# A change to a kernel

A Trainium2 kernel in raw Bass. Each change is traced through the code before it is run; then its result is given, and at the end why.

## The inputs

The reference program's inputs, by name, type and shape:

~~~text
L0_attn_x: float32 [16, 256, 128]
L0_attn_qkv_w: float32 [128, 384]
L0_attn_qkv_b: float32 [384]
L0_attn_out_w: float32 [128, 128]
L0_attn_out_b: float32 [128]
L0_attn_g_attn: float32 [128]
L0_attn_b_attn: float32 [128]
L0_attn_g1: float32 [128]
L0_attn_b1: float32 [128]
L0_attn_g2: float32 [128]
L0_attn_b2: float32 [128]
L0_attn_w_ctx: float32 [128, 128]
L0_attn_w_x: float32 [128, 128]
L0_attn_b_inl: float32 [128]
L0_attn_ff_w1: float32 [128, 512]
L0_attn_ff_b1: float32 [512]
L0_attn_ff_w2: float32 [512, 128]
L0_attn_ff_b2: float32 [128]
L0_ffn_up: float32 [8, 256, 128]
L0_ffn_gate: float32 [8, 256, 128]
L0_ffn_down: float32 [8, 128, 256]
L0_ffn_router: float32 [8, 128]
L0_ffn_w_up_s: float32 [256, 128]
L0_ffn_w_gate_s: float32 [256, 128]
L0_ffn_w_down_s: float32 [128, 256]
L0_c: float32 [16, 128]
L0_wmod: float32 [128, 768]
L1_attn_Wp: float32 [128, 40]
L1_attn_bp: float32 [40]
L1_attn_Wv: float32 [128, 128]
L1_attn_Wo: float32 [128, 128]
L1_ffn_router_w: float32 [128, 8]
L1_ffn_up_w: float32 [7, 128, 512]
L1_ffn_gate_w: float32 [7, 128, 512]
L1_ffn_down_w: float32 [7, 512, 128]
L1_ffn_shared_up_w: float32 [128, 512]
L1_ffn_shared_gate_w: float32 [128, 512]
L1_ffn_shared_down_w: float32 [512, 128]
L1_c: float32 [16, 128]
L1_wmod: float32 [128, 768]
~~~

## The kernel

This version passes the check below. Parts that the changes do not touch are left out, as marked.

~~~python
import concourse.bass as bass
from concourse import mybir
from contextlib import ExitStack
FP32 = mybir.dt.float32
BF16 = mybir.dt.bfloat16
ALU = mybir.AluOpType
ACT = mybir.ActivationFunctionType
AX_X = mybir.AxisListType.X
P = 128
BATCH, SEQ, D = 16, 256, 128
TOK = BATCH * SEQ
CH = 512
NCH = TOK // CH
BPC = CH // SEQ
HEADS0, HD0 = 16, 8
HEADS1, HD1, DEPTH = 8, 16, 5
LEAVES = 2 ** DEPTH
FF = 512
STEPS, DT = 8, 0.1
EPS = 1e-5
# ... lines 21 to 28 left out
def adaln_kernel(nc, a):
    ctx = ExitStack()
    with ctx:
        def sb(name, shape, dt=FP32):
            return ctx.enter_context(nc.sbuf_tensor(name, shape, dt))
        def sem(name):
            return ctx.enter_context(nc.semaphore(name))
        X = sb("X", [P, TOK])
        H = sb("H", [P, TILES * ROW])
        N = sb("N", [P, TOK])
        ATT = sb("ATT", [P, TOK])
        XS = sb("XS", [P, TOK])
        V = N
        ident = sb("ident", [P, P])
        identb = sb("identb", [P, P], BF16)
        center = sb("center", [P, P])
        meanm = sb("meanm", [P, P])
        maskqk = sb("maskqk", [P, P], BF16)
        maskkq = sb("maskkq", [P, P], BF16)
        qmask = sb("qmask", [P, 4])
        prefix = sb("prefix", [P, P])
        before = sb("before", [P, P])
# ... lines 51 to 56 left out
        wqkv = sb("wqkv", [P, 3 * D])
# ... lines 58 to 65 left out
        vb = sb("vb", [P, 2, D])
# ... lines 67 to 73 left out
        wp = sb("wp", [P, HEADS1 * DEPTH])
        bp = sb("bp", [P, 2, HEADS1 * DEPTH])
# ... lines 76 to 82 stand in the diff
        down0 = sb("down0", [P, E0 + 1, HID0 // P, D])
        rw0 = sb("rw0", [P, 8])
        up1 = H[:, 0:(E1 + 1) * HID1].rearrange("p (e h) -> p e h", e=E1 + 1)
        gate1 = ATT[:, 0:(E1 + 1) * HID1].rearrange("p (e h) -> p e h", e=E1 + 1)
        down1 = XS[:, 0:(E1 + 1) * HID1].rearrange("p (e j d) -> p e j d", e=E1 + 1, d=D)
        rw1 = sb("rw1", [P, 8])
# ... lines 89 to 100 stand in the diff
        pw = sb("pw", [P, 2, 4, 3 * P])
        zb = sb("zb", [P, 2 * HEADS1 * DEPTH])
        ez = sb("ez", [P, 2 * HEADS1 * DEPTH])
        pq = sb("pq", [P, 2 * HEADS1, DEPTH, 2])
        levels = [None, None] + [sb(f"level{d}", [P, 2 * HEADS1, 2 ** d]) for d in range(2, DEPTH + 1)]
# ... lines 106 to 112 stand in the diff
        small = sb("small", [P, 8, 40])
        pos = sb("pos", [P, TILES], mybir.dt.int32)
# ... lines 115 to 117 left out
        rows = [H[:, :].rearrange("p (t c) -> p t c", c=ROW), region[:, 0:TILES * ROW].rearrange("p (t c) -> p t c", c=ROW)]
        sorted_rows = [nc.dram_tensor(f"sorted_rows{l}", (SLOTS * P, ROW), FP32) for l in range(2)]
        token_rows = [nc.dram_tensor(f"token_rows{l}", (TOK + SLOTS * P, D), FP32) for l in range(2)]
        PS = ctx.enter_context(nc.psum_tensor("PS", [P, 8, CH], FP32))
        C_QB, C_KB, C_OUTB, C_GA, C_BA, C_G1, C_B1, C_G2, C_B2, C_INL, C_FB2 = range(11)
        def col(n):
# ... lines 124 to 138 stand in the diff
            "staged", "xt", "xt_sb", "logits", "logits_sb", "exp", "onehot", "counts", "step", "pos",
            "fill", "dispatched", "s_up", "s_silu", "s_hidden", "s_sum", "s_x",
            "xk", "xf", "up", "silu", "hidden", "ht", "hf", "down", "y", "back", "x")} for l in range(2)]
        for l in range(2):
            RS[l]["load"] = [sem(f"r{l}_load{n}") for n in range(RING)]
            RS[l]["sent"] = [sem(f"r{l}_sent{n}") for n in range(RING)]
            RS[l]["rows"] = [sem(f"r{l}_rows{n}") for n in range(2)]
        st_out = sem("st_out")
        va_ones = sem("va_ones")
# ... lines 148 to 153 stand in the diff
        LNO = 4
        LD_M0 = 11 * 16
# ... lines 156 to 159 left out
        @block.sync
        def _(sp):
            for dst, src in ((cT, a["cT"]), (wmod, a["wmod"]), (cols, a["cols"]), (center, a["center"]),
                             (meanm, a["meanm"])):
                sp.dma_start(dst[...], src).then_inc(ld_c, 16)
            for t in range(4):
# ... lines 166 to 172 stand in the diff
            for dst, src in ((down0, a["down0"]), (rw0, a["rw0"]),
# ... lines 174 to 186 stand in the diff
            for dst, src in ((gate1, a["gate1"]), (down1, a["down1"])):
                sp.dma_start(dst, src).then_inc(ld_m1, 16)
            def tiles(l):
                q = RS[l]
                sp.wait_ge(q["dispatched"], 16 * TILES)
                def load(i, off):
                    k, r = i * RING + off, off % RING
                    if off >= RING:
                        sp.wait_ge(q["xk"], k - RING + 1)
                        sp.wait_ge(q["y"], k - RING + 1)
                        sp.wait_ge(q["sent"][r], (i + off // RING) * 16)
                    sp.dma_start(slot_in[:, r, :], sorted_rows[l][bass.ds(k * P, P), :]).then_inc(q["load"][r], 16)
# ... lines 199 to 226 left out
        def _(pe):
# ... lines 228 to 245 left out
            pe.wait_ge(mod_silu, 1)
# ... lines 247 to 251 left out
            last.then_inc(mod_ps, 1)
            pe.wait_ge(ld_x, 64)
            pe.wait_ge(credit, 2)
            ln(LN_MODA0, X)
# ... lines 256 to 353 stand in the diff
            pe.wait_ge(ld_b, 80)
            pe.wait_ge(i_w, 1)
            for q in range(STEPS * NCH):
                half, n, k = q // (4 * STEPS), q // 4 % STEPS, q % 4
                s = slice((4 * half + k) * CH, (4 * half + k + 1) * CH)
                if n == 0:
                    if half:
                        pe.wait_ge(i_u, q - 3)
                    nc.tensor.matmul(PS[:, k, :], wctx[:, :], ATT[:, s], start=True, stop=False)
                    nc.tensor.matmul(PS[:, k, :], wxs[:, :], XS[:, s], start=False, stop=True).then_inc(i_p, 1)
                else:
                    pe.wait_ge(i_v, q - 3)
                    nc.tensor.matmul(PS[:, k, :], wxs[:, :], V[:, s], start=False, stop=True,
                                     skip_group_check=True).then_inc(i_p, 1)
            pe.wait_ge(i_h, NCH)
            ln(LN_G2, H)
            pe.wait_ge(ln_out, LNO + 32)
# ... lines 371 to 383 left out
            def moe(c):
# ... lines 385 to 490 left out
                with pe.Fori(0, NCH // 2) as i:
                    for k in range(2):
# ... lines 493 to 495 left out
                        for n in range(4):
                            last = nc.tensor.transpose(PS[:, k, n * P:(n + 1) * P], sqb[:, k, n * P:(n + 1) * P], ident[:, :])
# ... lines 498 to 500 left out
            pe.wait_ge(ln_out, LNO + 40)
            pe.wait_ge(ld_m0, LD_M0)
            moe(MOE[0])
# ... lines 504 to 510 stand in the diff
                for n in range(2):
                    x = N[:, b * SEQ + n * P:b * SEQ + (n + 1) * P]
                    nc.tensor.matmul(PS[:, 4, n * 40:(n + 1) * 40], x, wp[:, :], start=True, stop=True)
                    last = nc.tensor.matmul(PS[:, 4, (1 + n) * D:(2 + n) * D], x, wv1[:, :], start=True, stop=True)
                last.then_inc(b_zv, 1)
            def transpose_leaves(b):
                pe.wait_ge(b_lv, b + 1)
                if b:
                    pe.wait_ge(b_lw, b)
# ... lines 520 to 524 left out
                last.then_inc(b_lt, 1)
            def prefix_sums(b):
                pe.wait_ge(b_lf, b + 1)
                nc.tensor.matmul(PS[:, 5, :], prefix[:, :], lf[:, b % 2, :, :].rearrange("p g t -> p (g t)"),
                                 start=True, stop=True).then_inc(b_w, 1)
            def score_wave(b, g):
                w = 2 * b + g
                par = b % 2
# ... lines 533 to 535 left out
                mask = maskkq[:, :].rearrange("p (o q) -> p o q", o=1).to_broadcast([P, 2, P])
# ... lines 537 to 549 left out
            def weigh_wave(b, g):
# ... lines 551 to 557 left out
                for first in range(2):
                    for k in range(2):
                        for u in (first, 2 + first):
                            half = 64 * (u // 2)
# ... lines 562 to 596 left out
        def _(act):
# ... lines 598 to 604 left out
            nc.scalar.activation(sc[:, :, :], cT[:, :, :], ACT.Silu).then_inc(mod_silu, 1)
            def ln(call):
                with act.Fori(0, 2) as i:
                    for pair in range(2):
# ... lines 609 to 612 left out
                        for k in (2 * pair, 2 * pair + 1):
                            t = 8 * call + i * 4 + k
                            act.wait_ge(ln_var, t + 1)
                            nc.scalar.activation(rsb[:, k, :], PS[:, LN_PSV + k % 2, :], ACT.Ln,
                                                 bias=EPS).then_inc(ln_lv, 1)
                        for k in (2 * pair, 2 * pair + 1):
                            t = 8 * call + i * 4 + k
                            act.wait_ge(ln_lv, t + 3)
                            nc.scalar.activation(rsb[:, k, :], rsb[:, k, :], ACT.Exp, scale=-0.5).then_inc(ln_rs, 1)
# ... lines 622 to 672 stand in the diff
                if q >= 4:
                    act.wait_ge(i_v, q - 3)
                nc.scalar.activation(PS[:, 4 + q % 4, :], PS[:, q % 4, :], ACT.Tanh, bias=col(C_INL)).then_inc(i_u, 1)
            nc.scalar.preload_act_table_set(LN_EXP)
            ln(LN_G2)
            with act.Fori(0, NCH // 2) as i:
                for k in range(2):
                    t = i * 2 + k
                    for j in range(FF // P):
# ... lines 682 to 684 left out
                        nc.scalar.activation(sqb[:, j, :], PS[:, j, :], ACT.Gelu, bias=b1c[:, j:j + 1]).then_inc(f_g, 1)
            def moe(c):
                NH, HID, l, q = c["NH"], c["HID"], c["l"], RS[c["l"]]
                act.wait_ge(ln_out, LNO + 8 * c["ln"] + 8)
# ... lines 689 to 716 left out
                def weight(i, off):
# ... lines 718 to 721 left out
                    nc.scalar.activation(slot_out[:, r, :], PS[:, 6, 0:D], ACT.Copy,
                                         scale=slot_in[:, r, D + 1:D + 2]).then_inc(q["y"], 1)
# ... lines 724 to 749 left out
            def exps_wave(w):
                for i in range(2):
                    act.wait_ge(b_s, 2 * w + i + 1)
                    nc.scalar.activation(pw[:, w % 2, 2 * i:2 * i + 2, :], PS[:, 2 * i:2 * i + 2, 0:3 * P], ACT.Exp,
                                         scale=1.0 / DEPTH).then_inc(b_p, 1)
            def invert_sums1(b):
                act.wait_ge(b_av, 2 * b + 2)
                for j in range(4):
                    half, c = 64 * (j % 2), SEQ * (j // 2)
# ... lines 759 to 778 left out
        def _(dve):
# ... lines 780 to 804 left out
            def ln(call, dst, scale, shift):
                with dve.Fori(0, 2) as i:
                    for pair in range(2):
                        for k in (2 * pair, 2 * pair + 1):
                            t = 8 * call + i * 4 + k
                            dve.wait_ge(ln_rs, t + 1)
                            dve.wait_ge(ln_out, t + 1)
                            nc.vector.tensor_tensor(xnb[:, k, :], PS[:, LN_PSC + k, :], rsb[:, k, :],
                                                    ALU.mult).then_inc(ln_xn, 1)
                        for k in (2 * pair, 2 * pair + 1):
# ... lines 815 to 819 left out
                            else:
                                for b in range(BPC):
                                    c = i * 4 * BPC + k * BPC + b
                                    last = nc.vector.tensor_scalar(
                                        dst[:, bass.ds(c * SEQ, SEQ)], xnb[:, k, b * SEQ:(b + 1) * SEQ],
                                        scale[:, bass.ds(c, 1)], shift[:, bass.ds(c, 1)], ALU.mult, ALU.add)
# ... lines 826 to 883 stand in the diff
            dve.wait_ge(i_w, 2)
            ln(LN_G1, XS, g1s[:, 0:1], g1s[:, 1:2])
            def step_of(q):
                return q // (4 * STEPS), q // 4 % STEPS, q % 4
            def drive(q):
                half, n, k = step_of(q)
                s = slice((4 * half + k) * CH, (4 * half + k + 1) * CH)
                dve.wait_ge(i_u, q + 1)
                if n:
                    dve.wait_ge(i_x, q - 3)
                m = nc.vector.scalar_tensor_tensor(out=PS[:, 4 + k, :] if n else V[:, s], in0=XS[:, s], scalar=-DT * DT,
                                                   in1=PS[:, 4 + k, :], op0=ALU.mult, op1=ALU.add)
                m.then_inc(i_d if n else i_v, 1)
            def velocity(q):
                half, n, k = step_of(q)
# ... lines 899 to 934 left out
            def moe(c):
# ... lines 936 to 976 left out
                src, dst = cnt_a, cnt_b
                for n in (1, 2, 4, 8, 16):
                    nc.vector.tensor_copy(dst[:, 0:n, :], src[:, 0:n, :])
                    link(nc.vector.tensor_tensor(dst[:, n:, :], src[:, n:, :], src[:, 0:TILES - n, :], ALU.add))
                    src, dst = dst, src
# ... lines 982 to 1057 left out
            ln(LN_MODB0, N, mod[:, 0, 4, :], mod[:, 0, 3, :])
            dve.wait_ge(ld_m0, LD_M0)
# ... lines 1060 to 1066 stand in the diff
                for g in range(2):
                    last = nc.vector.tensor_copy(
                        va1[:, b % 4, :, g::2, HD1 * g:HD1 * (g + 1)],
                        PS[:, 4, D:3 * D].rearrange("p (n h d) -> p n h d", n=2, d=HD1)[:, :, g::2, :])
                last.then_inc(b_va, 1)
            def leaves(b):
                dve.wait_ge(b_ez, b + 1)
                L = b * 6
                nc.vector.tensor_scalar(ez[:, :], ez[:, :], 1.0, None, ALU.add).then_inc(b_st, 1)
                dve.wait_ge(b_st, L + 1)
                e = ez[:, :].rearrange("p (h d o) -> p h d o", d=DEPTH, o=1)
                nc.vector.reciprocal(pq[:, :, :, 0:1], e).then_inc(b_st, 1)
                dve.wait_ge(b_st, L + 2)
                nc.vector.tensor_scalar(pq[:, :, :, 1:2], pq[:, :, :, 0:1], -1.0, 1.0, ALU.mult, ALU.add).then_inc(b_st, 1)
                for d in range(2, DEPTH + 1):
                    dve.wait_ge(b_st, L + d + 1)
# ... lines 1083 to 1088 left out
                    last.then_inc(b_lv if d == DEPTH else b_st, 1)
            def copy_leaves(b):
                dve.wait_ge(b_lt, b + 1)
                nc.vector.tensor_copy(lf[:, b % 2, :, :].rearrange("p g t -> p (g t)"), PS[:, 5, :]).then_inc(b_lf, 1)
            def normalise1(b):
                dve.wait_ge(b_rec, b + 1)
                for j in range(4):
                    half, c = 64 * (j % 2), SEQ * (j // 2)
                    last = nc.vector.tensor_tensor(ao[32 * j:32 * j + 32, :], PS[half:half + 32, B_PSO + b % 2, c:c + SEQ],
                                                   rec[32 * j:32 * j + 32, :], ALU.mult)
                last.then_inc(b_on, 1)
            def residual1(b):
                dve.wait_ge(b_pj, b + 1)
# ... lines 1102 to 1108 stand in the diff
            values1(1)
            leaves(1)
# ... lines 1111 to 1122 left out
            dve.wait_ge(b_x, BATCH)
            ln(LN_MODB1, N, mod[:, 1, 4, :], mod[:, 1, 3, :])
# ... lines 1125 to 1153 stand in the diff
                pool.wait_ge(i_v, q + 1)
                nc.gpsimd.tensor_tensor(XS[:, s], XS[:, s], V[:, s], ALU.add).then_inc(i_x, 1)
            def moe(c):
                l, q = c["l"], RS[c["l"]]
                pool.wait_ge(ln_out, LNO + 8 * c["ln"] + 8)
                with pool.Fori(0, NCH // 2) as i:
                    for k in range(2):
                        t = i * 2 + k
                        pool.wait_ge(q["xt"], t + 1)
                        nc.gpsimd.tensor_copy(xnb[:, k, :], N[:, bass.ds(t * CH, CH)]).then_inc(q["staged"], 1)
# ... lines 1164 to 1168 left out
                def send(k):
                    r = k % RING
                    pool.wait_ge(q["y"], k + 1)
                    nc.gpsimd.indirect_dma_start(
                        token_rows[l][:, :], bass.IndirectOffsetOnAxis(slot_in[:, r, D:D + 1].bitcast(mybir.dt.int32), 0),
                        slot_out[:, r, :], None).then_inc(q["sent"][r], 16)
                for k in range(SLOTS):
# ... lines 1176 to 1182 stand in the diff
    import ml_dtypes
    import concourse.bacc as _bacc
# ... lines 1185 to 1251 left out
~~~

## The check

Each version is built for the chip and then run in the instruction-level simulator with its race detector on. The run must end, and the outputs must be finite and agree with the reference within bounds. A version can fail by a data race, a semaphore race, a deadlock, NaN or inf, wrong values, a read of memory that it has not written, or a refusal by the build. The simulator fills memory that was never written with NaN and refuses most reads of bytes that still belong to an earlier tile. The race detector takes semaphore waits and drains, with what follows from them, as order. Queue order serves between TensorE's matmuls and transposes, except in the row-tile case below; on another engine it does not order a compute instruction's write after an earlier compute instruction's read, whatever the distance. It also counts as data races, when nothing orders them, two engines on one PSUM bank and 32-partition quadrant, reads included; two matmuls from different row tiles of one tiling mode into one bank and quadrant; and two Pool instructions in which different Q7 cores both read or both write the same 16 partitions, the cores being counted from each operand's start partition. A wait on an engine's compute instruction covers its earlier compute instructions. Most reads of SBUF or PSUM bytes last written under another tensor's name are refused, padding included.

## Change 1, to the kernel above

~~~diff
--- before.py
+++ after.py
@@ -76,7 +76,7 @@
         wv1 = sb("wv1", [P, D])
         wo1 = sb("wo1", [P, D])
         region = sb("region", [P, 2 * (E0 + 1) * HID0])
-        va = region[:, 0:4 * HEADS0 * 64].rearrange("p (a n h c) -> p a n h c", a=2, n=2, c=64)
+        VAW = 2 * HEADS0 * 32 + 32
         va1 = region[:, 0:8 * HEADS1 * 64].rearrange("p (a n h c) -> p a n h c", a=4, n=2, c=64)
         up0 = region[:, 0:(E0 + 1) * HID0].rearrange("p (e h) -> p e h", e=E0 + 1)
         gate0 = region[:, (E0 + 1) * HID0:].rearrange("p (e h) -> p e h", e=E0 + 1)
@@ -89,12 +89,16 @@
         sqb = sb("sqb", [P, 4, CH])
         rsb = sb("rsb", [P, 4, CH])
         xnb = sb("xnb", [P, 4, CH])
-        nb = sb("nb", [P, 2, SEQ])
-        qm = sb("qm", [P, 2, 4, SEQ])
-        kf = sb("kf", [P, 2, SEQ])
-        mneg = sb("mneg", [P, 2, 4])
-        pr = sb("pr", [P, 2, 6 * P])
-        pT = sb("pT", [P, 2, 6, P])
+        qm = sb("qm", [P, 3, 4, SEQ])
+        kf = sb("kf", [P, 3, SEQ])
+        qbm = sb("qbm", [P, 4])
+        selb = sb("selb", [P, 4, P], BF16)
+        vones = sb("vones", [P, 56])
+        mx = sb("mx", [P, 2, 4, 4])
+        mxr = sb("mxr", [P, 2, 4, 4])
+        mxs = sb("mxs", [P, 2, P], BF16)
+        mrow = sb("mrow", [P, 2, 3 * P], BF16)
+        pr = sb("pr", [P, 6 * P])
         rec = sb("rec", [P, SEQ])
         ao = sb("ao", [P, SEQ])
         lf, lw = qm[:, :, 0:2, :], qm[:, :, 2:4, :]
@@ -106,7 +110,7 @@
         def table(x, n):
             return x[:, n * 256:(n + 1) * 256].rearrange("p (t e) -> p t e", e=8)
         qm_flat = qm[:, :, :, :].rearrange("p a g t -> p (a g t)")
-        pr_flat = pr[:, :, :].rearrange("p a t -> p (a t)")
+        pr_flat = pr[:, :]
         lgt, less, expl, cand, onehot, cnt_a, cnt_b = [table(qm_flat, n) for n in range(7)]
         steps8 = pr_flat[:, 0:320]
         place = table(pr_flat, 2)
@@ -124,15 +128,16 @@
             return cols[:, n:n + 1]
         ld_x, ld_c, ld_a, ld_b, ld_m0, ld_l1, ld_m1 = [sem(f"ld_{n}") for n in ("x", "c", "a", "b", "m0", "l1", "m1")]
         credit = sem("credit")
-        mod_silu, mod_ps, mod_done, mod_step = sem("mod_silu"), sem("mod_ps"), sem("mod_done"), sem("mod_step")
+        mod_silu, mod_ps, mod_step = sem("mod_silu"), sem("mod_ps"), sem("mod_step")
         ln_cen, ln_sq, ln_var, ln_lv, ln_rs, ln_xn, ln_out = [sem("ln_" + n) for n in ("cen", "sq", "var", "lv", "rs", "xn", "out")]
-        a_nb, a_qkps, a_qsb, a_vps, a_va = [sem("a_" + n) for n in ("nb", "qkps", "qsb", "vps", "va")]
-        a_s, a_mx, a_p, a_t, a_ptd, a_pta, a_av = [sem("a_" + n) for n in ("s", "mx", "p", "t", "ptd", "pta", "av")]
+        a_qkps, a_q, a_k, a_vps, a_va = [sem("a_" + n) for n in ("qkps", "q", "k", "vps", "va")]
+        a_s, a_mx, a_st, a_sp, a_mt, a_m = [sem("a_" + n) for n in ("s", "mx", "st", "sp", "mt", "m")]
+        a_t, a_p, a_sm, a_av = [sem("a_" + n) for n in ("t", "p", "sm", "av")]
         a_ln, a_rec, a_on, a_pj, a_att, a_h = [sem("a_" + n) for n in ("ln", "rec", "on", "pj", "att", "h")]
-        i_p, i_u, i_d, i_v, i_x, i_h, i_z, i_w = [sem("i_" + n) for n in ("p", "u", "d", "v", "x", "h", "z", "w")]
+        i_p, i_u, i_d, i_v, i_x, i_h, i_w = [sem("i_" + n) for n in ("p", "u", "d", "v", "x", "h", "w")]
         f_h, f_g, f_y, f_hy, f_x = [sem("f_" + n) for n in ("h", "g", "y", "hy", "x")]
-        b_nb, b_zv, b_z, b_va, b_ez, b_lv, b_lt, b_lf, b_w, b_lw, b_st = [
-            sem("b_" + n) for n in ("nb", "zv", "z", "va", "ez", "lv", "logits", "lf", "w", "lw", "st")]
+        b_zv, b_z, b_va, b_ez, b_lv, b_lt, b_lf, b_w, b_lw, b_st = [
+            sem("b_" + n) for n in ("zv", "z", "va", "ez", "lv", "logits", "lf", "w", "lw", "st")]
         b_s, b_p, b_av, b_ln, b_rec, b_on, b_pj, b_x = [
             sem("b_" + n) for n in ("s", "p", "av", "ln", "rec", "on", "pj", "x")]
         RS = [{n: sem(f"r{l}_{n}") for n in (
@@ -148,6 +153,9 @@
         block = ctx.enter_context(nc.Block())
         LN_PSC, LN_PSV = 0, 4
         A_PST, A_PSO, A_PSM = 4, 6, 7
+        A_UNITS = 8 * BATCH
+        A_LAG = 11
+        A_STEPS = 8 * (BATCH + 2)
         B_PSO = 6
         LN_EXP = "natural_log_exp_and_others"
         LN_MODA0, LN_ATTN, LN_G1, LN_G2, LN_MODB0, LN_MODA1, LN_MODB1 = range(7)
@@ -166,7 +174,8 @@
                 s = slice(t * TOK // 4, (t + 1) * TOK // 4)
                 sp.dma_start(X[:, s], a["xT"][:, s]).then_inc(ld_x, 16)
             for dst, src in ((wqkv, a["wqkv"]), (wout, a["wout"]), (vb, a["vb"]), (qmask, a["qmask"]),
-                             (ident, a["ident"]), (identb, a["identb"]), (maskqk, a["maskqk"])):
+                             (ident, a["ident"]), (identb, a["identb"]), (maskqk, a["maskqk"]),
+                             (maskkq, a["maskkq"])):
                 sp.dma_start(dst[...], src).then_inc(ld_a, 16)
             for dst, src in ((wctx, a["wctx"]), (wx, a["wx"]), (w1, a["w1"]), (w2, a["w2"]), (b1c, a["b1c"])):
                 sp.dma_start(dst[...], src).then_inc(ld_b, 16)
@@ -174,13 +183,12 @@
                              (rank, a["rank"]), (before, a["before"]), (ones, a["ones"]), (upto, a["upto"]),
                              (tile_starts, a["tile_starts"]), (tile_ids, a["tile_ids"]), (token_ids, a["token_ids"])):
                 sp.dma_start(dst[...], src).then_inc(ld_m0, 16)
-            for dst, src in ((wp, a["wp"]), (bp, a["bp"]), (wv1, a["wv1"]), (wo1, a["wo1"]), (prefix, a["prefix"]),
-                             (maskkq, a["maskkq"])):
+            for dst, src in ((wp, a["wp"]), (bp, a["bp"]), (wv1, a["wv1"]), (wo1, a["wo1"]), (prefix, a["prefix"])):
                 sp.dma_start(dst[...], src).then_inc(ld_l1, 16)
             sp.dma_start(rw1[:, :], a["rw1"]).then_inc(ld_m1, 16)
             for l in range(2):
                 sp.dma_start(sorted_rows[l][:, :], a["empty_rows"]).then_inc(RS[l]["fill"], 16)
-            sp.wait_ge(a_av, 8 * BATCH)
+            sp.wait_ge(a_av, 4 * BATCH)
             for dst, src in ((up0, a["up0"]), (gate0, a["gate0"])):
                 sp.dma_start(dst, src).then_inc(ld_m0, 16)
             sp.wait_ge(i_h, NCH)
@@ -256,98 +264,145 @@
             pe.wait_ge(ln_out, LNO + 8)
             ln(LN_ATTN, H)
             pe.wait_ge(ln_out, LNO + 16)
-            pe.wait_ge(ld_a, 112)
-            def scores(b, par, u):
-                g = u % 4
-                s = 2 * (u % 2)
-                if u == 0:
-                    pe.wait_ge(a_qsb, b + 1)
-                mask = maskqk[:, :].rearrange("p (o k) -> p o k", o=1).to_broadcast([P, 2, P])
+            pe.wait_ge(ld_a, 128)
+            pe.wait_ge(mod_step, 6)
+            mask_qk = maskqk[:, :].rearrange("p (o k) -> p o k", o=1).to_broadcast([P, 2, P])
+            mask_kq = maskkq[:, :].rearrange("p (o k) -> p o k", o=1).to_broadcast([P, 2, P])
+            def project_qk(b):
+                if b == 1:
+                    pe.wait_ge(a_q, 1)
+                    pe.wait_ge(a_k, 1)
+                elif b:
+                    pe.wait_ge(a_m, b - 1)
+                x = N[:, b * SEQ:(b + 1) * SEQ]
+                nc.tensor.matmul(PS[:, A_PSM, 0:SEQ], wqkv[:, 0:D], x, start=True, stop=True)
+                nc.tensor.matmul(PS[:, A_PSM, SEQ:2 * SEQ], wqkv[:, D:2 * D], x, start=True, stop=True).then_inc(a_qkps, 1)
+            def project_v(b):
+                if b + 1 < BATCH:
+                    pe.wait_ge(a_q, b + 2)
+                    pe.wait_ge(a_k, b + 2)
+                else:
+                    pe.wait_ge(a_m, b)
                 for n in range(2):
-                    nc.tensor.matmul(PS[:, s + n, P:3 * P].rearrange("p (o k) -> p o k", o=2), identb[:, :], mask,
-                                     start=True, stop=True)
-                for n in range(2):
-                    r = slice(64 * (u // 4) + 32 * n, 64 * (u // 4) + 32 * n + 32)
-                    nc.tensor.matmul(PS[:, s + n, 0:SEQ], qm[r, par, g, P:SEQ], kf[r, par, :],
-                                     start=False, stop=True, skip_group_check=True)
-                for n in range(2):
-                    r = slice(64 * (u // 4) + 32 * n, 64 * (u // 4) + 32 * n + 32)
-                    last = nc.tensor.matmul(PS[:, s + n, SEQ:SEQ + P], qm[r, par, g, 0:P], kf[r, par, 0:P],
-                                            start=False, stop=True, skip_group_check=True)
-                last.then_inc(a_s, 1)
-            def transposes(U, ub):
-                pe.wait_ge(a_p, U + 1)
-                if not (type(U) is int and U == 0):
-                    pe.wait_ge(a_ptd, U)
-                    pe.wait_ge(a_pta, U)
-                for n, k in enumerate((4, 0, 5, 2)):
-                    nc.tensor.transpose(PS[:, A_PST, n * P:(n + 1) * P], pr[:, ub, k * P:(k + 1) * P], ident[:, :])
-                for n, k in enumerate((1, 3)):
-                    last = nc.tensor.transpose(PS[:, A_PST + 1, n * P:(n + 1) * P], pr[:, ub, k * P:(k + 1) * P],
-                                               ident[:, :])
-                last.then_inc(a_t, 1)
-            def weigh(U, b, par, u):
-                ub = u % 2
-                pe.wait_ge(a_ptd, U + 1)
-                pe.wait_ge(a_pta, U + 1)
-                if u == 0:
-                    pe.wait_ge(a_va, b + 1)
-                    if not (type(b) is int and b == 0):
-                        pe.wait_ge(a_on, b)
-                g, c = u % 4, SEQ * (u // 4)
-                for k in range(2):
-                    for n in range(2):
-                        h = 4 * (2 * (u // 4) + n) + g
-                        blocks = pT[:, ub, 4 + n, :] if k else pT[:, ub, 2 * n:2 * n + 2, :].rearrange("p n q -> p (n q)")
-                        last = nc.tensor.matmul(PS[64 * n:64 * n + 64, A_PSO, c + P * k:c + SEQ], va[:, par, k, h, :],
-                                                blocks, start=(g == 0 and k == 0), stop=(g == 3 and k == 1))
-                last.then_inc(a_av, 1)
+                    m = nc.tensor.matmul(PS[:, A_PSM, n * D:(n + 1) * D], N[:, b * SEQ + n * P:b * SEQ + (n + 1) * P],
+                                         wqkv[:, 2 * D:3 * D], start=True, stop=True)
+                m.then_inc(a_vps, 1)
+            def transpose_maxima(b):
+                pe.wait_ge(a_sp, b + 1)
+                pe.wait_ge(a_va, b + 1)
+                if b >= 2:
+                    pe.wait_ge(a_att, b - 1)
+                for n, block in enumerate((0, 1, 1)):
+                    m = nc.tensor.matmul(PS[:, A_PSM, n * P:(n + 1) * P], mxs[:, block, :], identb[:, :],
+                                         start=True, stop=True)
+                m.then_inc(a_mt, 1)
             def out_project(b):
                 pe.wait_ge(a_on, b + 1)
-                if not (type(b) is int and b == BATCH - 1):
-                    pe.wait_ge(a_va, b + 2)
+                if b == BATCH - 2:
+                    pe.wait_ge(a_m, BATCH)
+                elif b == BATCH - 1:
+                    pe.wait_ge(a_att, b)
                 nc.tensor.matmul(PS[:, A_PSM, SEQ:2 * SEQ], wout[:, :], ao[:, :], start=True, stop=True).then_inc(a_pj, 1)
-            def project_qk(b, par, first=False):
-                pe.wait_ge(a_nb, b + 1)
-                if not first:
-                    pe.wait_ge(a_att, b - 1)
-                nc.tensor.matmul(PS[:, A_PSM, 0:SEQ], wqkv[:, 0:D], nb[:, par, :], start=True, stop=True)
-                nc.tensor.matmul(PS[:, A_PSM, SEQ:2 * SEQ], wqkv[:, D:2 * D], nb[:, par, :],
-                                 start=True, stop=True).then_inc(a_qkps, 1)
-            def project_v(b, par):
-                pe.wait_ge(a_qsb, b + 1)
+            def row_masks(t):
+                if t >= 2:
+                    pe.wait_ge(a_mx, t - 1)
                 for n in range(2):
-                    last = nc.tensor.matmul(PS[:, A_PSM, n * D:(n + 1) * D], nb[:, par, n * P:(n + 1) * P],
-                                            wqkv[:, 2 * D:3 * D], start=True, stop=True)
-                last.then_inc(a_vps, 1)
-            def batch(b, par, head, tail):
-                for u in range(8):
-                    U = b * 8 + u
-                    scores(b, par, u)
-                    if u >= 1 or head:
-                        transposes(U - 1, (u + 1) % 2)
-                    if u >= 2:
-                        weigh(U - 2, b, par, u - 2)
-                    elif head:
-                        weigh(U - 2, b - 1, 1 - par, u + 6)
-                    if u == 3 and head:
-                        out_project(b - 1)
-                    if u == 4 and tail:
-                        project_qk(b + 1, 1 - par, first=(type(b) is int and b == 0))
-                    if u == 6 and tail:
-                        project_v(b + 1, 1 - par)
-            project_qk(0, 0, first=True)
-            project_v(0, 0)
-            batch(0, 0, False, True)
-            with pe.Fori(0, BATCH // 2 - 1) as i:
-                batch(i * 2 + 1, 1, True, True)
-                batch(i * 2 + 2, 0, True, True)
-            batch(BATCH - 1, 1, True, False)
-            U = 8 * BATCH - 1
-            transposes(U, 1)
-            weigh(U - 1, BATCH - 1, 1, 6)
-            weigh(U, BATCH - 1, 1, 7)
-            out_project(BATCH - 1)
+                    nc.tensor.matmul(PS[:, 2 * (t % 2) + n, P:3 * P].rearrange("p (o k) -> p o k", o=2), identb[:, :],
+                                     mask_qk, start=True, stop=True)
+            def row_scores(t, low):
+                b, g = t // 8, t % 8 // 2
+                for n in range(2):
+                    j = 2 * (t % 2) + n
+                    r = slice(32 * j, 32 * j + 32)
+                    if low:
+                        m = nc.tensor.matmul(PS[:, j, SEQ:SEQ + P], qm[r, b % 3, g, 0:P], kf[r, b % 3, 0:P],
+                                             start=False, stop=True, skip_group_check=True)
+                    else:
+                        m = nc.tensor.matmul(PS[:, j, 0:SEQ], qm[r, b % 3, g, P:SEQ], kf[r, b % 3, :],
+                                             start=False, stop=True, skip_group_check=True)
+                if low:
+                    m.then_inc(a_s, 1)
+            def minus_maxima(v):
+                b, g, pair = v // 8, v % 8 // 2, (2 * (v % 2), 2 * (v % 2) + 1)
+                if v % 8 == 0:
+                    pe.wait_ge(a_m, b + 1)
+                if v:
+                    pe.wait_ge(a_p, v)
+                for j in pair:
+                    r = slice(32 * j, 32 * j + 32)
+                    nc.tensor.matmul(PS[:, A_PST + j % 2, 0:3 * P], selb[r, g, :], mrow[r, b % 2, :], start=True, stop=True)
+                    for j in pair:
+                        nc.tensor.matmul(PS[:, A_PST + j % 2, 0:4 * P].rearrange("p (n q) -> p n q", n=2)[:, :, 0:P],
+                                         identb[:, :], mask_kq, start=False, stop=True, skip_group_check=True)
+            def key_scores(v, high):
+                b, g = v // 8, v % 8 // 2
+                for n in range(2):
+                    j = 2 * (v % 2) + n
+                    r = slice(32 * j, 32 * j + 32)
+                    if high:
+                        m = nc.tensor.matmul(PS[:, A_PST + n, SEQ:SEQ + P], kf[r, b % 3, P:SEQ], qm[r, b % 3, g, P:SEQ],
+                                             start=False, stop=True, skip_group_check=True)
+                    else:
+                        m = nc.tensor.matmul(PS[:, A_PST + n, 0:SEQ], kf[r, b % 3, 0:P], qm[r, b % 3, g, :],
+                                             start=False, stop=True, skip_group_check=True)
+                if high:
+                    m.then_inc(a_t, 1)
+            def sums(w):
+                b, g = w // 4, w % 4
+                pe.wait_ge(a_p, 2 * w + 2)
+                if g == 0 and b:
+                    pe.wait_ge(a_ln, b)
+                for k in range(2):
+                    for j in range(4):
+                        m = nc.tensor.matmul(PS[32 * j:32 * j + 32, A_PSO, SEQ + P * k:2 * SEQ],
+                                             vones[:, 24 - HD0 * g:56 - HD0 * g], pw[:, w % 2, j, SEQ * k:SEQ + P * k],
+                                             start=(g == 0 and k == 0), stop=True, skip_group_check=True,
+                                             tile_position=(0, 32 * j))
+                m.then_inc(a_sm, 1)
+            def weigh(w):
+                b, g = w // 4, w % 4
+                if g == 0:
+                    pe.wait_ge(a_va, b + 1)
+                    if b:
+                        pe.wait_ge(a_on, b)
+                for k in range(2):
+                    for j in range(4):
+                        o = b % 2 * VAW + (HEADS0 * k + 4 * j + g) * 32 + 24 - HD0 * g
+                        m = nc.tensor.matmul(PS[32 * j:32 * j + 32, A_PSO, P * k:SEQ], region[:, o:o + 32],
+                                             pw[:, w % 2, j, SEQ * k:SEQ + P * k], start=False, stop=True,
+                                             skip_group_check=True, tile_position=(0, 32 * j))
+                m.then_inc(a_av, 1)
+            project_qk(0)
+            for t in range(A_STEPS):
+                b, u, v = t // 8, t % 8, t - A_LAG
+                rows_on, keys_on = t < A_UNITS, 0 <= v < A_UNITS
+                if u == 0 and b < BATCH:
+                    pe.wait_ge(a_q, b + 1)
+                    pe.wait_ge(a_k, b + 1)
+                if rows_on:
+                    row_masks(t)
+                if keys_on:
+                    minus_maxima(v)
+                if rows_on:
+                    row_scores(t, False)
+                if keys_on:
+                    key_scores(v, False)
+                if rows_on:
+                    row_scores(t, True)
+                if keys_on:
+                    key_scores(v, True)
+                if v % 2 == 0 and 0 <= v // 2 - 1 < 4 * BATCH:
+                    sums(v // 2 - 1)
+                if v % 2 == 1 and 0 <= v // 2 - 1 < 4 * BATCH:
+                    weigh(v // 2 - 1)
+                if u == 1 and 1 <= b <= BATCH:
+                    transpose_maxima(b - 1)
+                if u == 3 and b + 1 < BATCH:
+                    project_qk(b + 1)
+                if u == 6 and b < BATCH:
+                    project_v(b)
+                if u == 7 and b >= 2:
+                    out_project(b - 2)
             pe.wait_ge(a_h, BATCH)
             ln(LN_G1, H)
             pe.wait_ge(ln_out, LNO + 24)
@@ -504,7 +559,7 @@
             pe.wait_ge(RS[0]["x"], NCH + 2)
             ln(LN_MODA1, X)
             pe.wait_ge(ln_out, LNO + 48)
-            pe.wait_ge(ld_l1, 96)
+            pe.wait_ge(ld_l1, 80)
             def project_zv(b):
                 if b:
                     pe.wait_ge(b_va, b)
@@ -622,51 +677,59 @@
             nc.scalar.preload_act_table_set(LN_EXP)
             ln(LN_MODA0)
             ln(LN_ATTN)
-            act.wait_ge(ld_a, 112)
-            def exps(U, u):
-                ub, s = u % 2, 2 * (u % 2)
-                act.wait_ge(a_mx, U + 1)
-                for n in range(2):
-                    nc.scalar.activation(pr[:, ub, n * SEQ:(n + 1) * SEQ], PS[:, s + n, 0:SEQ], ACT.Exp,
-                                         bias=mneg[:, ub, n:n + 1])
-                for n in range(2):
-                    last = nc.scalar.activation(pr[:, ub, (4 + n) * P:(5 + n) * P], PS[:, s + n, SEQ:SEQ + P],
-                                                ACT.Exp, bias=mneg[:, ub, 2 + n:3 + n])
-                last.then_inc(a_p, 1)
-            def copy_transposed(U, ub):
-                act.wait_ge(a_t, U + 1)
-                nc.scalar.activation(pT[:, ub, 4:6, :], PS[:, A_PST + 1, 0:2 * P].rearrange("p (n k) -> p n k", n=2),
-                                     ACT.Copy).then_inc(a_pta, 1)
+            act.wait_ge(ld_a, 128)
+            def queries(b):
+                act.wait_ge(a_qkps, b + 1)
+                if b >= 3:
+                    act.wait_ge(a_t, 8 * (b - 2))
+            def query(b, g):
+                m = nc.scalar.activation(qm[:, b % 3, g, :], PS[:, A_PSM, 0:SEQ], ACT.Identity, bias=qbm[:, g:g + 1],
+                                         scale=qmask[:, g:g + 1])
+                if g == 3:
+                    m.then_inc(a_q, 1)
+            def copy_maxima(b):
+                act.wait_ge(a_mt, b + 1)
+                if b >= 2:
+                    act.wait_ge(a_t, 8 * (b - 1))
+                nc.scalar.activation(mrow[:, b % 2, :], PS[:, A_PSM, 0:3 * P], ACT.Copy).then_inc(a_m, 1)
+            def exps(v):
+                w, j = v // 2, 2 * (v % 2)
+                act.wait_ge(a_t, v + 1)
+                if w >= 2:
+                    act.wait_ge(a_av, w - 1)
+                nc.scalar.activation(pw[:, w % 2, j:j + 2, :], PS[:, A_PST:A_PST + 2, 0:3 * P], ACT.Exp).then_inc(a_p, 1)
             def invert_sums(b):
-                act.wait_ge(a_av, 8 * b + 8)
-                for j in range(4):
-                    half, c = 64 * (j % 2), SEQ * (j // 2)
-                    last = nc.scalar.activation(rec[32 * j:32 * j + 32, :], PS[half + 32:half + 64, A_PSO, c:c + SEQ], ACT.Ln)
-                last.then_inc(a_ln, 1)
+                act.wait_ge(a_sm, 4 * b + 4)
+                if b:
+                    act.wait_ge(a_on, b)
+                nc.scalar.activation(rec[:, :], PS[:, A_PSO, SEQ:2 * SEQ], ACT.Ln).then_inc(a_ln, 1)
                 act.wait_ge(a_ln, b + 1)
                 nc.scalar.activation(rec[:, :], rec[:, :], ACT.Exp, scale=-1.0).then_inc(a_rec, 1)
             def add_bias(b):
                 act.wait_ge(a_pj, b + 1)
-                nc.scalar.activation(ATT[:, bass.ds(b * SEQ, SEQ)], PS[:, A_PSM, SEQ:2 * SEQ], ACT.Identity,
+                nc.scalar.activation(ATT[:, b * SEQ:(b + 1) * SEQ], PS[:, A_PSM, SEQ:2 * SEQ], ACT.Identity,
                                      bias=col(C_OUTB)).then_inc(a_att, 1)
-            def batch(b, par, head, tail):
-                for u in range(8):
-                    U = b * 8 + u
-                    if u == 2 and head:
-                        invert_sums(b - 1)
-                    if u >= 1 or head:
-                        copy_transposed(U - 1, (u + 1) % 2)
-                    exps(U, u)
-                    if u == 3 and head:
-                        add_bias(b - 1)
-            batch(0, 0, False, True)
-            with act.Fori(0, BATCH // 2 - 1) as i:
-                batch(i * 2 + 1, 1, True, True)
-                batch(i * 2 + 2, 0, True, True)
-            batch(BATCH - 1, 1, True, False)
-            copy_transposed(8 * BATCH - 1, 1)
-            invert_sums(BATCH - 1)
-            add_bias(BATCH - 1)
+            act.wait_ge(mod_step, 6)
+            queries(0)
+            for g in range(4):
+                query(0, g)
+            for t in range(A_STEPS):
+                b, u, v = t // 8, t % 8, t - A_LAG
+                if 0 <= v < A_UNITS:
+                    exps(v)
+                if u == 1 and 1 <= b <= BATCH:
+                    copy_maxima(b - 1)
+                if u == 3 and b >= 2:
+                    invert_sums(b - 2)
+                if u == 4 and b + 1 < BATCH:
+                    queries(b + 1)
+                    query(b + 1, 0)
+                    query(b + 1, 1)
+                if u == 5 and b + 1 < BATCH:
+                    query(b + 1, 2)
+                    query(b + 1, 3)
+                if u == 7 and b >= 2:
+                    add_bias(b - 2)
             ln(LN_G1)
             for q in range(STEPS * NCH):
                 act.wait_ge(i_p, q + 1)
@@ -826,58 +889,61 @@
                             last.then_inc(ln_out, 1)
             ln(LN_MODA0, H, mod[:, 0, 1, :], mod[:, 0, 0, :])
             ln(LN_ATTN, N, col(C_GA), col(C_BA))
-            dve.wait_ge(ld_a, 112)
-            def maxima(U, u):
-                ub, s = u % 2, 2 * (u % 2)
-                dve.wait_ge(a_s, U + 1)
-                nc.vector.reduce_max(mneg[:, ub, 0:2], PS[:, s:s + 2, 0:SEQ], AX_X, negate=True)
-                nc.vector.reduce_max(mneg[:, ub, 2:4], PS[:, s:s + 2, SEQ:SEQ + P], AX_X, negate=True).then_inc(a_mx, 1)
-            def copy_transposed(U, ub):
-                dve.wait_ge(a_t, U + 1)
-                nc.vector.tensor_copy(pT[:, ub, 0:4, :].rearrange("p n k -> p (n k)"), PS[:, A_PST, :]).then_inc(a_ptd, 1)
-            def queries(b, par):
+            dve.wait_ge(ld_a, 128)
+            nc.vector.tensor_scalar(selb[:, :, :], qmask[:, :].rearrange("p (g o) -> p g o", o=1).to_broadcast([P, 4, P]),
+                                    0.0, None, ALU.is_gt).then_inc(mod_step, 1)
+            nc.vector.tensor_scalar(qbm[:, :], qmask[:, :], col(C_QB), None, ALU.mult).then_inc(mod_step, 1)
+            def maxima(t):
+                g, j, s = t % 8 // 2, 2 * (t % 2), 2 * (t % 2)
+                dve.wait_ge(a_s, t + 1)
+                nc.vector.reduce_max(mx[:, 1, j:j + 2, g], PS[:, s:s + 2, 0:SEQ], AX_X, negate=True)
+                nc.vector.reduce_max(mx[:, 0, j:j + 2, g], PS[:, s:s + 2, SEQ:SEQ + P], AX_X, negate=True).then_inc(a_mx, 1)
+            def split_maxima(b):
+                parts = mxs[:, :, :].rearrange("p n (j g s) -> p n j g s", j=4, s=HD0)
+                dve.wait_ge(a_mx, 8 * b + 8)
+                if b:
+                    dve.wait_ge(a_mt, b)
+                nc.vector.tensor_copy(parts[:, :, :, :, 0], mx[:, :, :, :]).then_inc(a_st, 1)
+                dve.wait_ge(a_st, 3 * b + 1)
+                nc.vector.tensor_tensor(mxr[:, :, :, :], mx[:, :, :, :], parts[:, :, :, :, 0], ALU.subtract).then_inc(a_st, 1)
+                nc.vector.tensor_tensor(parts[:, :, :, :, 1], mx[:, :, :, :], parts[:, :, :, :, 0],
+                                        ALU.subtract).then_inc(a_st, 1)
+                dve.wait_ge(a_st, 3 * b + 3)
+                nc.vector.tensor_tensor(parts[:, :, :, :, 2], mxr[:, :, :, :], parts[:, :, :, :, 1],
+                                        ALU.subtract).then_inc(a_sp, 1)
+            def keys(b):
                 dve.wait_ge(a_qkps, b + 1)
-                for g in range(4):
-                    nc.vector.tensor_scalar(qm[:, par, g, :], PS[:, A_PSM, 0:SEQ], col(C_QB), qmask[:, g:g + 1],
-                                                   ALU.add, ALU.mult)
-                nc.vector.tensor_scalar(kf[:, par, :], PS[:, A_PSM, SEQ:2 * SEQ], col(C_KB), None, ALU.add).then_inc(a_qsb, 1)
-            def values(b, par):
+                if b >= 3:
+                    dve.wait_ge(a_t, 8 * (b - 2))
+                nc.vector.tensor_scalar(kf[:, b % 3, :], PS[:, A_PSM, SEQ:2 * SEQ], col(C_KB), None, ALU.add).then_inc(a_k, 1)
+            def values(b):
+                o = b % 2 * VAW
                 dve.wait_ge(a_vps, b + 1)
-                for g in range(4):
-                    last = nc.vector.tensor_tensor(
-                        va[:, par, :, g::4, HD0 * g:HD0 * (g + 1)],
-                        PS[:, A_PSM, 0:2 * D].rearrange("p (n h d) -> p n h d", n=2, d=HD0)[:, :, g::4, :],
-                        vb[:, :, :].rearrange("p n (h d) -> p n h d", d=HD0)[:, :, g::4, :], ALU.add)
-                last.then_inc(a_va, 1)
+                if b >= 2:
+                    dve.wait_ge(a_av, 4 * (b - 1))
+                nc.vector.tensor_tensor(region[:, o:o + 2 * HEADS0 * 32].rearrange("p (k c) -> p k c", c=32)[:, :, 24:32],
+                                        PS[:, A_PSM, 0:2 * D].rearrange("p (k d) -> p k d", d=HD0),
+                                        vb[:, :, :].rearrange("p n (h d) -> p (n h) d", d=HD0), ALU.add).then_inc(a_va, 1)
             def normalise(b):
                 dve.wait_ge(a_rec, b + 1)
-                for j in range(4):
-                    half, c = 64 * (j % 2), SEQ * (j // 2)
-                    last = nc.vector.tensor_tensor(ao[32 * j:32 * j + 32, :], PS[half:half + 32, A_PSO, c:c + SEQ],
-                                                   rec[32 * j:32 * j + 32, :], ALU.mult)
-                last.then_inc(a_on, 1)
-            def batch(b, par, head, tail):
-                for u in range(8):
-                    U = b * 8 + u
-                    maxima(U, u)
-                    if u >= 1 or head:
-                        copy_transposed(U - 1, (u + 1) % 2)
-                    if u == 2 and head:
-                        normalise(b - 1)
-                    if u == 4 and tail:
-                        queries(b + 1, 1 - par)
-                    if u == 6 and tail:
-                        values(b + 1, 1 - par)
-            queries(0, 0)
-            dve.wait_ge(va_ones, 5)
-            values(0, 0)
-            batch(0, 0, False, True)
-            with dve.Fori(0, BATCH // 2 - 1) as i:
-                batch(i * 2 + 1, 1, True, True)
-                batch(i * 2 + 2, 0, True, True)
-            batch(BATCH - 1, 1, True, False)
-            copy_transposed(8 * BATCH - 1, 1)
-            normalise(BATCH - 1)
+                dve.wait_ge(a_av, 4 * b + 4)
+                if b:
+                    dve.wait_ge(a_pj, b)
+                nc.vector.tensor_tensor(ao[:, :], PS[:, A_PSO, 0:SEQ], rec[:, :], ALU.mult).then_inc(a_on, 1)
+            dve.wait_ge(va_ones, 4)
+            keys(0)
+            for t in range(A_STEPS):
+                b, u = t // 8, t % 8
+                if t < A_UNITS:
+                    maxima(t)
+                if u == 4 and b + 1 < BATCH:
+                    keys(b + 1)
+                if u == 5 and b >= 2:
+                    normalise(b - 2)
+                if u == 6 and b < BATCH:
+                    values(b)
+                if u == 7 and b < BATCH:
+                    split_maxima(b)
             dve.wait_ge(ld_b, 80)
             nc.vector.tensor_scalar(wxs[:, :], wx[:, :], DT * DT, None, ALU.mult).then_inc(i_w, 1)
             nc.vector.tensor_scalar(g1s[:, :], cols[:, C_G1:C_B1 + 1], 1.0 / (DT * DT), None, ALU.mult).then_inc(i_w, 1)
@@ -1060,7 +1126,7 @@
             moe(MOE[0])
             dve.wait_ge(RS[0]["x"], NCH + 2)
             ln(LN_MODA1, N, mod[:, 1, 1, :], mod[:, 1, 0, :])
-            dve.wait_ge(ld_l1, 96)
+            dve.wait_ge(ld_l1, 80)
             def values1(b):
                 dve.wait_ge(b_zv, b + 1)
                 nc.vector.tensor_tensor(zb[:, :], PS[:, 4, 0:80], bp[:, :, :].rearrange("p n z -> p (n z)"), ALU.add).then_inc(b_z, 1)
@@ -1102,7 +1168,7 @@
                 s = slice(b * SEQ, (b + 1) * SEQ)
                 nc.vector.scalar_tensor_tensor(out=X[:, s], in0=PS[:, B_PSO + b % 2, 0:SEQ], scalar=gab[:, 2, b:b + 1],
                                                in1=X[:, s], op0=ALU.mult, op1=ALU.add).then_inc(b_x, 1)
-            dve.wait_ge(va_ones, 8)
+            dve.wait_ge(va_ones, 7)
             values1(0)
             leaves(0)
             copy_leaves(0)
@@ -1125,29 +1191,22 @@
             moe(MOE[1])
         @block.gpsimd
         def _(pool):
-            def stage(b, par):
-                if not (type(b) is int and b < 2):
-                    pool.wait_ge(a_vps, b - 1)
-                nc.gpsimd.tensor_copy(nb[:, par, :], N[:, bass.ds(b * SEQ, SEQ)]).then_inc(a_nb, 1)
             def residual(b):
                 pool.wait_ge(a_att, b + 1)
-                s = bass.ds(b * SEQ, SEQ)
+                s = slice(b * SEQ, (b + 1) * SEQ)
                 nc.gpsimd.tensor_tensor(H[:, s], H[:, s], ATT[:, s], ALU.add).then_inc(a_h, 1)
             def clear_values(x, count, width):
                 nc.gpsimd.memset(x, 0.0).then_inc(va_ones, 1)
                 for g in range(32 // width):
                     pool.wait_ge(va_ones, count + 1)
                     nc.gpsimd.memset(x[:, :, :, g::32 // width, 32 + width * g:32 + width * (g + 1)], 1.0).then_inc(va_ones, 1)
-            clear_values(va, 0, HD0)
-            pool.wait_ge(ln_out, LNO + 16)
-            stage(0, 0)
-            stage(1, 1)
-            with pool.Fori(0, BATCH // 2 - 1) as i:
-                for k in range(2):
-                    stage(i * 2 + k + 2, k)
-                    residual(i * 2 + k)
-            residual(BATCH - 2)
-            residual(BATCH - 1)
+            nc.gpsimd.memset(region[:, 0:2 * VAW], 0.0).then_inc(va_ones, 1)
+            nc.gpsimd.memset(vones[:, :], 0.0).then_inc(va_ones, 1)
+            nc.gpsimd.memset(mxs[:, :, :], 0.0).then_inc(va_ones, 1)
+            pool.wait_ge(va_ones, 3)
+            nc.gpsimd.memset(vones[:, 24:32], 1.0).then_inc(va_ones, 1)
+            for b in range(BATCH):
+                residual(b)
             for q in range(STEPS * NCH):
                 c = 4 * (q // (4 * STEPS)) + q % 4
                 s = slice(c * CH, (c + 1) * CH)
@@ -1176,7 +1235,7 @@
                     send(k)
             moe(MOE[0])
             pool.wait_ge(RS[0]["x"], NCH + 2)
-            clear_values(va1, 5, HD1)
+            clear_values(va1, 4, HD1)
             moe(MOE[1])
 def kernel(**inputs):
     import numpy as np
~~~

### Trace

1. Hunks, in diff order.
   - `va` goes. `VAW` = 1056 addresses `region`.
   - `nb`, `mneg` and `pT` go. `qm` and `kf` become three deep, and `pr` drops to 768 columns. `qbm`, `selb`, `vones`, `mx`, `mxr`, `mxs` and `mrow` are new.
   - `pr_flat` is `pr[:, :]`. `mod_done`, `i_z`, `b_nb` and several `a_` semaphores go, and others arrive.
   - `A_UNITS` = 128, `A_LAG` = 11, `A_STEPS` = 144.
   - `maskkq` moves to `ld_a` (128), and `ld_l1` becomes 80. The weight load waits `a_av` 64.
   - PE: row scores in banks 0-3, key scores in banks 4-5, sums and values in bank 6, projections and maxima in bank 7.
   - ACT: queries, `mrow`, exps into `pw`, inverse sums, bias.
   - DVE: `selb`, `qbm`, maxima, split, keys, values, normalise.
   - Pool: four memsets, then `residual`. `va_ones` totals change to 4 and 7.

2. Space, in bytes per partition. Removed: `nb` 2048, `mneg` 32, `pT` 6144, half of `pr` 3072, total 11296. Added: `qm` 4096, `kf` 1024, `qbm` 16, `selb` 1024, `vones` 224, `mx` and `mxr` 256, `mxs` 512, `mrow` 1536, total 8688. The sum falls. `qm_flat` has 3072 columns and the seven tables need 1792. `table(pr_flat, 2)` ends at 768, the new width. Uses in left-out lines cannot be seen.

3. DMA counts. `ld_a` has 8 transfers, 8*16 = 128, as waited. `ld_l1` has 5, giving 80. `va_ones`: region 1, vones 2, mxs 3, ones 4. Then `clear_values(va1, 4, HD1)` gives 5, 6, 7, as waited. `mod_step` 6 rests on four earlier increments in left-out lines, so it stays undecided.

4. Is the nested `for j in pair` in `minus_maxima` harmful? For v=0: start bank 4, mask banks 4 and 5, start bank 5, mask banks 4 and 5. Bank 4 gets the mask twice. In bank 5 the first mask falls in columns 0:128 and 256:384, which the later `start=True` over 0:384 overwrites. A masked score lowered twice still gives an exponential of zero for an ordinary large negative mask. Unmasked entries add 0. The wait `a_p` v keeps banks 4 and 5 free of the previous exps. This is wasteful, not wrong.

5. Row tiles. `row_scores` uses row tile j in bank j only. `key_scores` for v even puts tiles 0, 1 in banks 4, 5, and for v odd tiles 2, 3. Between the two lies `pe.wait_ge(a_p, v)`, which rests on `a_t` v, so different row tiles never meet in one bank.

6. Maxima. `mx[:, 1]` comes from the high queries and `mx[:, 0]` from the low ones. The blocks (0, 1, 1) match the key-score columns q0, q1, q1. `mxs` columns 32j+8g+s transpose onto partition 32j+8g+s, and `selb[r, g]` sums the three parts. `a_st` per batch: copy 3b+1, then two more to 3b+3, as waited. The next `maxima` writes `mx` only after the wait on 3b+3, so its readers are finished. `mxr` is rewritten after `a_mt` b, which followed `a_sp` b. Zeros of `mxs` come before `dve.wait_ge(va_ones, 4)`.

7. Value windows. Last chunk: o = 31*32 + 24 - 24 = 992 for g=3. The largest end is chunk 28 with g=0, 28*32+24+32 = 952. The rest of the window is zero from the memset. Sums clear bank 6 bits per quadrant with `start=(g == 0 and k == 0)`, so the values' `start=False` first write overwrites and the later ones add. Arithmetic holds.

8. Bank 7 after the first projection. `project_qk(0)` writes bank 7 columns 0:512 and raises `a_qkps` to 1. On ACT: `act.wait_ge(a_qkps, b + 1)`, then four `query(0, g)` reading `PS[:, A_PSM, 0:SEQ]` on 128 partitions. On DVE: `dve.wait_ge(a_qkps, b + 1)`, then `nc.vector.tensor_scalar(kf[:, b % 3, :], PS[:, A_PSM, SEQ:2 * SEQ], ...)`. Does anything order the two readers?
   - ACT additionally waits `ld_a` 128 and `mod_step` 6. DVE raised the latter before its `keys(0)`, so it orders `selb` and `qbm`, but not `keys(0)`.
   - DVE additionally waits `va_ones` 4, from Pool.
   - `a_q` and `a_k` are awaited only by PE, for b=0 at t=0 and for b=1 inside `project_qk(1)`. Neither reader waits on the other.
   
   Both read bank 7 in all four quadrants in disjoint columns. The Trainium skill's PSUM page says a ScalarE read against a VectorE read of one bank and quadrant collides, disjoint columns included. The check counts reads too. Nothing closes this.

9. A middle trip, b=5. `queries(5)` and `keys(5)` are both placed at u=4 of t=36. ACT waits `a_qkps` 6 and `a_t` 24, and DVE the same two. The pair is again unordered. The last, b=15, repeats it. The collision recurs in all sixteen batches.

10. Bank 6 also. `invert_sums(0)` on ACT, at t=19, waits `a_sm` 4 and reads `PS[:, A_PSO, SEQ:2 * SEQ]`. PE raised `a_sm` 4 in `sums(3)` at v=8, t=19. At t=20 it passes `a_p` 9, given by `exps(8)`, which ACT issues before the Ln. Then `weigh(3)` has g=3, so it has no wait, and it writes bank 6 columns 0:256. That write and the Ln read are unordered in all quadrants.

11. Same bank, one batch later. `sums(4)` at v=10, t=21, waits `a_p` 10 and `a_ln` 1, not `a_on` 1. `normalise(0)` on DVE, at t=21, reads `PS[:, A_PSO, 0:SEQ]`. The row mask at t=21 waits `a_mx` 20, that is `maxima(19)`, before `normalise(0)` in DVE order. So PE writes and the DVE read meet as well. Only `weigh(4)` waits `a_on` 1.

12. Other bank 7 reuses. `project_v(0)` waits `a_q` 2 and `a_k` 2, so both readers of batch 1 are finished. `transpose_maxima` waits `a_va` b+1, and `out_project` follows `a_on` b+1. Progress: `project_v(0)` at t=6 needs queries and keys of batch 1, produced at t=4 and t=5 from `project_qk(1)` at t=3. DVE reaches them with `maxima(5)`. No cycle shows.

13. Weighing. Counts, layout, zero fills and progress hold. The double mask is harmless. The bank 7 pair is met first, right after the first projection, with no order on any schedule. The bank 6 pairs follow around t=19 to 21. The forecast is a data race reported as a PSUM bank conflict between ACT's `query(0, g)` and DVE's `keys(0)`.

Verdict before the run: it fails with a data race (chance of passing: 4 in 100).

### Result

The version failed with a data race.

~~~text
PsumBankConflict: PSUM bank conflict (core 0): Activation READ(PS) and the earlier DVE READ(PS) both use PSUM bank 7, partitions 0-31, and nothing orders them: the earlier instruction is DVE instruction #59 and engine Activation is only synchronized with DVE instructions through #58.
Prior Instruction I-10582 : DVE TensorScalarPtr wait:S[a_qkps]>=1 out=[dt.float32@kf_set:[[768, 128], [1, 256]]] in=[dt.float32@PS_set+3840:[[4096, 128], [1, 256]], dt.float32@cols_set+1:[[16, 128], [1, 1]]] op0=AluOpType.add reverse0=False op1=AluOpType.bypass reverse1=False apply_transpose=False is_tensor_scalar_addr=False is_scalar_tensor_tensor=False is_tensor_tensor_scan=False negate_second_output=False  update:S[a_k]++1
Current Instruction I-8251 : ACT Activation wait:S[a_qkps]>=1 out=[dt.float32@qm_set:[[3072, 128], [1, 256]]] in=[dt.float32@PS_set+3584:[[4096, 128], [1, 256]], dt.float32@qbm_set:[[4, 128], [1, 1]], dt.float32@qmask_set:[[4, 128], [1, 1]], 0] func=ActivationFunctionType.Identity 
  Fil
~~~

## Trying a fix

Step 8: DVE #59 is `keys(0)`'s read, ACT's is `query(0, g)`; `queries` must await `a_k`. Steps 10 and 11 need `a_av` before the Ln and `a_on` before `sums`. `out_project(b)` likewise overwrites bank 7 under `values(b + 2)` and needs `a_va`.

~~~diff
--- before.py
+++ after.py
@@ -303,4 +303,6 @@
                 elif b == BATCH - 1:
                     pe.wait_ge(a_att, b)
+                else:
+                    pe.wait_ge(a_va, b + 3)
                 nc.tensor.matmul(PS[:, A_PSM, SEQ:2 * SEQ], wout[:, :], ao[:, :], start=True, stop=True).then_inc(a_pj, 1)
             def row_masks(t):
@@ -352,5 +354,5 @@
                 pe.wait_ge(a_p, 2 * w + 2)
                 if g == 0 and b:
-                    pe.wait_ge(a_ln, b)
+                    pe.wait_ge(a_on, b)
                 for k in range(2):
                     for j in range(4):
@@ -681,4 +683,5 @@
             def queries(b):
                 act.wait_ge(a_qkps, b + 1)
+                act.wait_ge(a_k, b + 1)
                 if b >= 3:
                     act.wait_ge(a_t, 8 * (b - 2))
@@ -701,4 +704,5 @@
             def invert_sums(b):
                 act.wait_ge(a_sm, 4 * b + 4)
+                act.wait_ge(a_av, 4 * b + 4)
                 if b:
                     act.wait_ge(a_on, b)
~~~

Bank 7 readers then run DVE before ACT, and `out_project` follows `values`; bank 6 passes from `weigh` to the Ln, `normalise` and the next `sums`. The new risk is deadlock. `invert_sums(0)` at t=19 needs `weigh(3)` at t=20, which needs only `a_p` 9, already given. `sums(4)` at t=21 needs `normalise(0)`, after `maxima(21)`, whose scores precede it. `out_project(13)` waits `a_va` 16, which `values(15)` gives. Left-out lines, likely the `mod_step` count, remain a doubt. Chance of passing: 82 in 100.

The patched version passed the check.

The run confirms the four edits together; none was tested alone, and the patched version was not run on a chip. It cures the conflict, giving up overlap of the two projection readers and of bank 6's readers with PE. PE's `a_k` waits are now redundant. The forecast's "which needs only `a_p` 9" is false: before `weigh(3)`, `row_masks(20)` waits `a_mx` 19. Its phrase "overwrites bank 7 under `values(b + 2)`" is too strong: `out_project` writes columns 256:512 and `values` reads columns 0:256, so no value is overwritten, but the two meet in one bank and its quadrants with no order. Its `mod_step` doubt was a guess at left-out lines.

## Why change 1 failed

The check asks for an order between two engines on one PSUM bank and quadrant, reads included. Change 1 gave the query half of the projection to ACT and left the key half on DVE, and no wait orders the two reads. Before the change DVE alone read the query and key projection, `invert_sums` waited for all eight `a_av` of its batch, the next `weigh` for `a_on`, and `out_project` for `a_va`. A chip is exposed: the PSUM page measured colliding reads at disjoint columns returning mostly wrong data. Whether these two would overlap in time was not run.

The trace in hindsight. The forecast was right. Step 8 decided it; the message confirms that pair.

False:
- Step 7, "The largest end is chunk 28 with g=0": with g=3, chunk 31 starts at 992 and ends at 1024, still below 1056.
- Step 11, "Only `weigh(4)` waits `a_on` 1": `out_project(0)` and `invert_sums(1)` wait for it too.
- Step 12, "DVE reaches them with `maxima(5)`": `keys(1)` follows `maxima(4)`, and the queries are on ACT.

Step 8's list of PE's waits on `a_q` and `a_k` is incomplete: PE also waits for them at the start of each later batch and in `project_v`, and the wait inside `project_qk(1)` is for batch 0's reads. None of this orders one reader after the other.

Step 12 also passed `out_project` on `a_on`, though `values(2)` reads bank 7 unordered with `out_project(0)`; the patched version adds `a_va, b + 3`. It orders the pairs of steps 10 and 11 through `a_av, 4 * b + 4` and `a_on, b`. The message shown reports none of these three pairs. Step 3 left `mod_step` open; the pass shows that its wait of 6 is met.

To carry over. When two engines access one PSUM bank and 32-partition quadrant, look for a wait, direct or through other engines, that orders one access after the other. A producer semaphore that two readers share does not order them against each other, and disjoint columns do not help.
